# A change to a kernel

A Trainium2 kernel in raw Bass. Each change is traced through the code before it is run; then its result is given, and at the end why.

## The kernel

This version passes the check below. Parts that the changes do not touch are left out, as marked.

~~~python
import concourse.bass as bass
from concourse import mybir
from contextlib import ExitStack
def gnn_moe_program(nc, x, adj, nets, a_col, router, w1, w2, edges_row, edges_col, br, biases, gamma, beta, out):
    f32 = mybir.dt.float32
    f32r = mybir.dt.float32r
    i32 = mybir.dt.int32
    u32 = mybir.dt.uint32
    ALU = mybir.AluOpType
    ACT = mybir.ActivationFunctionType
    AX = mybir.AxisListType
    ACTIVATION, VECTOR = mybir.EngineType.Activation, mybir.EngineType.DVE
    P = 128
    B, N, D = x.shape
    C = N // P
    E = edges_row.shape[1]
    K = E // P
    H = 4
    DH = D // H
    X = br.shape[0]
    F = w1.shape[1] // X
    FC = F // P
    EW = F
    assert EW == FC * D
    TOP = 2
    ROWS = B * H
    G = 2
    NP = B // G
    T = G * C
    CAPACITY = float(-(-B * N * 5 // 4 // X))
    SLOPE = 0.2
    LN_EPS = 1e-5
    LOG_EPS = 1e-8
    LOW = -1e30
    ctx = ExitStack()
    with ctx:
        def sb(name, shape, dt=f32):
            return ctx.enter_context(nc.sbuf_tensor(name, shape, dt))
        def sem(name):
            return ctx.enter_context(nc.semaphore(name))
        x_sb = sb("x_sb", [P, B * N // P * D])
        v_sb = sb("v_sb", [P, B * K * D])
        uT_sb = v_sb
        nets_sb = sb("nets_sb", [P, 3 * D])
        w1_parts = sb("w1_parts", [P, 2 * X * EW], f32r)
        w2_sb = sb("w2_sb", [P, X * EW])
        gamma_sb = sb("gamma_sb", [P, D])
        beta_sb = sb("beta_sb", [P, D])
        router_sb = sb("router_sb", [P, X])
        br_sb = sb("br_sb", [B, X])
        biases_sb = sb("biases_sb", [X, F + D])
        adj_sb = sb("adj_sb", [P, C * N])
        a_sb = sb("a_sb", [P, 1])
        a_heads = sb("a_heads", [P, H])
# ... lines 55 to 70 left out
        before = sb("before", [P, K * E])
# ... lines 72 to 83 left out
        same = sb("same", [P, E + 1])
        start_low = sb("start_low", [P, E])
        is_last = sb("is_last", [P, E])
        stats = sb("stats", [P, 2 * T * 6])
        mean_var = sb("mean_var", [P, 2 * T * 2])
        var_eps = sb("var_eps", [P, 2 * T])
        rstd = sb("rstd", [P, 2 * T])
        minus_mean = sb("minus_mean", [P, 2 * T])
        shift = sb("shift", [P, 2 * T])
        z = sb("z", [P, 2 * T * D])
        z_hi = sb("z_hi", [P, 2 * T * D], f32r)
        z_lo = sb("z_lo", [P, 2 * T * D], f32r)
        gathered = sb("gathered", [P, 2 * G * 2 * E])
        q_low = sb("q_low", [P, 2 * G * E])
        act_q = sb("act_q", [P, 2 * G * E])
        av = sb("av", [P, 2 * G * K * D])
        target_hot, adj_pick = av[:, 0:K * N], av[:, K * N:2 * K * N]
        yT = sb("yT", [P, 2 * G * N])
        u = sb("u", [P, 2 * T * D])
        logits_e = sb("logits_e", [P, K * ROWS])
        scan = sb("scan", [ROWS, E])
        at_last = sb("at_last", [ROWS, E])
        seg_max = sb("seg_max", [ROWS, E])
        shifted = sb("shifted", [ROWS, E])
# ... lines 108 to 111 left out
        route = sb("route", [B, 18 * X])
        top_i = sb("top_i", [B, 8], u32)
        small = sb("small", [B, 16])
        spread_w = sb("spread_w", [B, B * 2 * TOP])
        expertT = sb("expertT", [X, (TOP + 1) * B])
        weight_bc = sb("weight_bc", [P, B * 2 * TOP])
        offsets_i = sb("offsets_i", [P, B * TOP], i32)
        b1_sel = sb("b1_sel", [P, FC * TOP * B])
        b2_mix = sb("b2_mix", [P, B])
        w1_sel = sb("w1_sel", [P, 2 * G * TOP * 2 * EW], f32r)
        w2_sel = gathered
        hT = sb("hT", [P, 2 * G * TOP * FC * N])
        sT = yT
        w1_sb = hT
        uT_hi, uT_lo = z_hi, z_lo
        centred = q_low
        psum = ctx.enter_context(nc.psum_tensor("psum", [P, 8 * 512], f32))
        banks = [psum[:, n * 512:(n + 1) * 512] for n in range(8)]
        XCH = 8
        s_edges, s_nets, s_adj, s_route_in, s_w1_in, s_w2_in = (sem(n) for n in (
            "s_edges", "s_nets", "s_adj", "s_route_in", "s_w1_in", "s_w2_in"))
        s_x = [sem(f"s_x_in{n}") for n in range(XCH)]
        s_const, s_ident, s_heads, s_prep, s_prep_pe, s_sorted, s_hots, s_adj_pe, s_adj_dve, s_log = (
            sem(n) for n in ("s_const", "s_ident", "s_heads", "s_prep", "s_prep_pe", "s_sorted", "s_hots",
                             "s_adj_pe", "s_adj_dve", "s_log"))
        s_same, s_mm = sem("s_same"), sem("s_mm")
        s_stats, s_mv, s_ve, s_rstd, s_z, s_zhi, s_zlo, s_G, s_gt, s_vp, s_vs, s_lr, s_e = (
            sem(n) for n in ("s_stats", "s_mv", "s_ve", "s_rstd", "s_z", "s_zhi", "s_zlo", "s_G", "s_gt",
                             "s_vp", "s_vs", "s_lr", "s_e"))
        s_sm, s_sm_pe, s_sm_act = sem("s_sm"), sem("s_sm_pe"), sem("s_sm_act")
        s_av, s_y, s_ys, s_o, s_x1, s_shift, s_u_dve, s_u_act, s_t, s_ut = (
            sem(n) for n in ("s_av", "s_y", "s_ys", "s_o", "s_x1", "s_shift", "s_u_dve", "s_u_act", "s_t", "s_ut"))
        s_rt, s_rt_pe, s_rt_act = sem("s_rt"), sem("s_rt_pe"), sem("s_rt_act")
        s_w1_hi, s_w1_lo, s_uhi, s_ulo, s_xb = (sem(n) for n in ("s_w1_hi", "s_w1_lo", "s_uhi", "s_ulo", "s_xb"))
        s_w1, s_w2, s_h, s_gelu, s_f, s_s, s_tr, s_c, s_res, s_out = (
            sem(n) for n in ("s_w1", "s_w2", "s_h", "s_gelu", "s_f", "s_s", "s_tr", "s_c", "s_res", "s_out"))
        block = ctx.enter_context(nc.Block())
        def live(n):
            return not isinstance(n, int) or 0 <= n < NP
        def turns(eng, lag, turn, first=0):
            head = max(lag + lag % 2, 2)
            for i in range(first, head):
                turn(i, i % 2)
            with eng.Fori(head // 2, NP // 2) as j:
                turn(2 * j, 0)
                turn(2 * j + 1, 1)
            for i in range(NP, NP + lag):
                turn(i, i % 2)
        def cut(t, b, width, at=0, n=None):
            return t[:, bass.ds(b * width + at, width if n is None else n)]
        def load_offsets(engine, n):
            _, values = nc.values_load_multi_w_load_instructions(
                offsets_i[0:1, bass.ds(n * G * TOP, G * TOP)], engines=[engine], min_val=0, max_val=(X - 1) * EW,
                skip_runtime_bounds_check_because="the offsets are clamped to the table where they are computed")
            return values
        W_LIN, W_VAL, W_OUT = (nets_sb[:, n * D:(n + 1) * D] for n in range(3))
        def layer_norm_scale(pool, n, s, done):
            var = cut(mean_var, s, 2 * T).rearrange("p (t k) -> p t k", k=2)[:, :, 1]
            nc.gpsimd.tensor_tensor(cut(var_eps, s, T), var, ln_eps[:, :], ALU.add).then_inc(s_ve, 1)
            pool.wait_ge(s_ve, done + n + 1)
            nc.gpsimd.tensor_tensor(cut(rstd, s, T), cut(var_eps, s, T), minus_half[:, :],
                                    ALU.pow).then_inc(s_rstd, 1)
        def statistics(src, s):
            for t in range(T):
                last = nc.vector.bn_stats(cut(stats, s, T * 6, t * 6, 6), src[:, t * D:(t + 1) * D])
            last.then_inc(s_stats, 1)
        def means(s):
            for t in range(T):
                last = nc.vector.bn_aggr(cut(mean_var, s, T * 2, t * 2, 2), cut(stats, s, T * 6, t * 6, 6))
            last.then_inc(s_mv, 1)
        def normed(dst, src, s, slots, done):
            for t in slots:
                last = nc.vector.tensor_scalar(dst[:, t * D:(t + 1) * D], src[:, t * D:(t + 1) * D],
                                               cut(mean_var, s, 2 * T, 2 * t, 1), cut(rstd, s, T, t, 1),
                                               ALU.subtract, ALU.mult)
            last.then_inc(done, 1)
        @block.sync
        def _(sp):
            step = B // XCH
            def load_x(n):
                sp.dma_start(x_sb[:, n * step * C * D:(n + 1) * step * C * D]
                             .rearrange("p (b k) -> p b k", b=step),
                             x[n * step:(n + 1) * step].rearrange("b (p c) d -> p b (c d)", p=P)
                             ).then_inc(s_x[n], 16)
            sp.dma_start(edges_row_i[:], edges_row[0].partition_broadcast(P)).then_inc(s_edges, 16)
            sp.dma_start(edges_col_i[:], edges_col).then_inc(s_edges, 16)
            load_x(0)
            sp.dma_start(nets_sb[:], nets).then_inc(s_nets, 16)
            sp.dma_start(a_sb[:], a_col).then_inc(s_nets, 16)
            sp.dma_start(adj_sb[:].rearrange("p (c m) -> p c m", c=C),
# ... lines 202 to 208 left out
            sp.dma_start(beta_sb[:], beta.partition_broadcast(P)).then_inc(s_route_in, 16)
            sp.dma_start(w1_sb[:, 0:X * EW], w1).then_inc(s_w1_in, 16)
            sp.dma_start(w2_sb[:], w2).then_inc(s_w2_in, 16)
            with sp.Fori(0, NP) as n:
# ... lines 213 to 215 left out
            sp.wait_ge(s_out, 16 * NP)
        @block.gpsimd
        def _(pool):
            nc.gpsimd.iota(count_row[:], [[1, N]], base=0, channel_multiplier=0,
                           allow_small_or_imprecise_dtypes=True).then_inc(s_const, 1)
            nc.gpsimd.iota(edge_col[:], [[P, K]], base=0, channel_multiplier=1,
                           allow_small_or_imprecise_dtypes=True).then_inc(s_const, 1)
            nc.gpsimd.iota(node_col[:], [[1, C]], base=0, channel_multiplier=C,
                           allow_small_or_imprecise_dtypes=True).then_inc(s_const, 1)
            nc.gpsimd.iota(node_row[:].rearrange("p (c n) -> p c n", c=C), [[1, C], [C, P]], base=0,
                           channel_multiplier=0, allow_small_or_imprecise_dtypes=True).then_inc(s_const, 1)
            nc.gpsimd.memset(log_eps[:], LOG_EPS).then_inc(s_const, 1)
            nc.gpsimd.memset(same[:], 0.0).then_inc(s_const, 1)
            nc.gpsimd.memset(a_heads[:], 0.0).then_inc(s_const, 1)
            nc.gpsimd.memset(ones[:], 1.0).then_inc(s_const, 1)
            nc.gpsimd.memset(minus_half[:], -0.5).then_inc(s_const, 1)
            nc.gpsimd.memset(minus_one[:], -1.0).then_inc(s_const, 1)
            nc.gpsimd.memset(ln_eps[:], LN_EPS).then_inc(s_const, 1)
            nc.gpsimd.memset(ident[:], 0.0).then_inc(s_ident, 1)
            pool.wait_ge(s_ident, 1)
            nc.gpsimd.affine_select(out=ident[:], in_=ident[:], compare_op=ALU.not_equal, fill=1.0, base=0,
                                    pattern=[[-1, P]], channel_multiplier=1).then_inc(s_ident, 1)
            pool.wait_ge(s_const, 11)
            def turn(n, s):
                pool.wait_ge(s_mv, n + 1)
                layer_norm_scale(pool, n, s, 0)
            turn(0, 0)
            pool.wait_ge(s_sorted, 2)
            for c in range(C):
                nc.gpsimd.tensor_scalar(cut(source_of, c, E), cut(sorted_row, 0, E), node_col[:, c:c + 1], None,
                                        ALU.is_equal).then_inc(s_hots, 1)
            turn(1, 1)
            for k in range(K):
                nc.gpsimd.tensor_scalar(cut(target_hot, k, N), count_row[:], sorted_col[:, 2 * k + 1:2 * k + 2],
                                        None, ALU.is_equal).then_inc(s_hots, 1)
            turns(pool, 0, turn, 2)
            for k in range(K):
                nc.gpsimd.tensor_scalar(cut(spread, k, N), node_row[:], sorted_col[:, 2 * k:2 * k + 1], None,
                                        ALU.is_equal).then_inc(s_hots, 1)
            pool.wait_ge(s_same, 1)
            nc.gpsimd.tensor_scalar(start_low[:], same[:, 0:E], -LOW, LOW, ALU.mult, ALU.add).then_inc(s_hots, 1)
            nc.gpsimd.tensor_scalar(is_last[:], same[:, 1:E + 1], -1.0, 1.0, ALU.mult,
                                    ALU.add).then_inc(s_hots, 1)
            pool.wait_ge(s_w1_hi, 1)
            nc.gpsimd.tensor_tensor(w1_parts[:, X * EW:2 * X * EW], w1_sb[:, 0:X * EW],
                                    w1_parts[:, 0:X * EW].bitcast(f32), ALU.subtract).then_inc(s_w1_lo, 1)
            def turn(n, s):
                pool.wait_ge(s_mv, NP + n + 1)
                if not isinstance(n, int) or n >= 2:
                    pool.wait_ge(s_u_act, n - 1)
                    pool.wait_ge(s_u_dve, n - 1)
                mean = cut(mean_var, s, 2 * T).rearrange("p (t k) -> p t k", k=2)[:, :, 0]
                nc.gpsimd.tensor_tensor(cut(minus_mean, s, T), mean, minus_one[:, :], ALU.mult).then_inc(s_mm, 1)
                layer_norm_scale(pool, n, s, NP)
                pool.wait_ge(s_rstd, NP + n + 1)
                nc.gpsimd.tensor_tensor(cut(shift, s, T), cut(minus_mean, s, T), cut(rstd, s, T),
                                        ALU.mult).then_inc(s_shift, 1)
            turns(pool, 0, turn)
            pool.wait_ge(s_route_in, 16 * 5)
            def turn(i, r):
                if live(i):
                    pool.wait_ge(s_uhi, i + 1)
                    nc.gpsimd.tensor_tensor(cut(uT_lo, r, G * N), cut(uT_sb, i, G * N),
                                            cut(uT_hi, r, G * N).bitcast(f32), ALU.subtract).then_inc(s_ulo, 1)
                if live(i - 4):
                    pool.wait_ge(s_mv, 2 * NP + i - 4 + 1)
                    layer_norm_scale(pool, i - 4, r, 2 * NP)
                if live(i):
                    pair = cut(x_sb, i, T * D).rearrange("p (t d) -> p t d", t=T)
                    nc.gpsimd.tensor_tensor(pair, pair, beta_sb[:].unsqueeze(1).to_broadcast([P, T, D]),
                                            ALU.add).then_inc(s_xb, 1)
            turns(pool, 4, turn)
        @block.scalar
        def _(act):
            nc.scalar.preload_act_table_set("natural_log_exp_and_others")
            act.wait_ge(s_const, 11)
            act.wait_ge(s_nets, 32)
            for h in range(H):
                nc.scalar.copy(a_heads[h * DH:(h + 1) * DH, h:h + 1],
                               a_sb[h * DH:(h + 1) * DH, :]).then_inc(s_heads, 1)
            act.wait_ge(s_prep_pe, 2)
            act.wait_ge(s_prep, PREP_GATHER)
            nc.scalar.copy(sorted_row[:], banks[6]).then_inc(s_sorted, 1)
            nc.scalar.copy(sorted_col[:], banks[7][:, 0:2 * K]).then_inc(s_sorted, 1)
            def turn(i, r):
                if live(i - 2):
                    n, s = i - 2, r
                    act.wait_ge(s_z, n + 1)
                    nc.scalar.copy(cut(z_hi, s, T * D), cut(z, s, T * D)).then_inc(s_zhi, 1)
                if live(i - 3):
                    n, s = i - 3, (r + 1) % 2
                    act.wait_ge(s_G, n + 1)
                    nc.scalar.copy(cut(gathered, s, G * 2 * E), psum[:, 2 * s * 512:(2 * s + G) * 512]
                                   ).then_inc(s_gt, 1)
                if live(i - 4):
                    n, s = i - 4, r
                    act.wait_ge(s_vp, n + 1)
                    nc.scalar.mul(cut(q_low, s, G * E), banks[4 + s], SLOPE)
                    nc.scalar.copy(cut(v_sb, n, G * K * D), banks[6]).then_inc(s_vs, 1)
            turns(act, 4, turn)
            act.wait_ge(s_adj_dve, 2)
            nc.scalar.activation(log_adj[:], adj_edge[:], ACT.Ln, bias=log_eps[:]).then_inc(s_log, 1)
            act.wait_ge(s_sm, SM_SHIFTED)
            nc.scalar.activation(expo[:], shifted[:], ACT.Exp).then_inc(s_sm_act, 1)
            act.wait_ge(s_w1_in, 16)
            nc.scalar.copy(w1_parts[:, 0:X * EW], w1_sb[:, 0:X * EW]).then_inc(s_w1_hi, 1)
            def turn(i, r):
                if live(i - 2):
                    n, s = i - 2, r
                    act.wait_ge(s_y, n + 1)
                    nc.scalar.copy(cut(yT, s, G * N), banks[s]).then_inc(s_ys, 1)
                if live(i - 8):
                    n, s = i - 8, r
                    act.wait_ge(s_t, n + 1)
                    for g in range(G):
                        last = nc.scalar.activation(cut(uT_sb, n, G * N, g * N, N),
                                                    banks[4 + s][:, g * N:(g + 1) * N], ACT.Copy,
                                                    accum_out=cut(usum, n, G, g, 1))
                    last.then_inc(s_ut, 1)
                if live(i - 6):
                    n, s = i - 6, r
                    act.wait_ge(s_shift, n + 1)
                    if isinstance(i, int) and i >= NP:
                        act.wait_ge(s_t, n - 1)
                    for c in range(C):
                        t = C + c
                        last = nc.scalar.activation(cut(u, s * T + t, D), cut(x_sb, n, T * D, t * D, D),
                                                    ACT.Identity, bias=cut(shift, s, T, t, 1),
                                                    scale=cut(rstd, s, T, t, 1))
                    last.then_inc(s_u_act, 1)
            turns(act, 8, turn)
            for n, (at, src) in enumerate(((0, 1), (3, 7))):
                act.wait_ge(s_rt, (RT_MAX1, RT_MAX2)[n])
                nc.scalar.activation(route[:, (src + 2) * X:(src + 3) * X], route[:, src * X:(src + 1) * X],
                                     ACT.Exp, bias=small[:, at:at + 1],
                                     accum_out=small[:, at + 1:at + 2]).then_inc(s_rt_act, 1)
            act.wait_ge(s_rt, RT_DIFF)
            nc.scalar.activation(small[:, 8:9], small[:, 7:8], ACT.Exp).then_inc(s_rt_act, 1)
            nc.scalar.preload_act_table(ACT.Gelu)
            def split_u(n, s):
                nc.scalar.copy(cut(uT_hi, s, G * N), cut(uT_sb, n, G * N)).then_inc(s_uhi, 1)
            def choose_w1(s, g, offsets):
                for k in range(TOP):
                    chosen = w1_parts[:].rearrange("p (h e) -> p h e", h=2)[:, :, bass.ds(offsets[g * TOP + k], EW)]
                    last = nc.scalar.copy(cut(w1_sel, (s * G + g) * TOP + k, 2 * EW)
                                          .rearrange("p (h e) -> p h e", h=2), chosen)
                last.then_inc(s_w1, 1)
            split_u(0, 0)
            act.wait_ge(s_w1_lo, 1)
            act.wait_ge(s_rt, RT_OFFSETS)
            offsets = load_offsets(ACTIVATION, 0)
            for g in range(G):
                choose_w1(0, g, offsets)
            act.wait_ge(s_rt, RT_B1)
            def turn(n, s):
                more = live(n + 1) and not (isinstance(n, int) and n == NP - 1)
                offsets = load_offsets(ACTIVATION, n + 1) if more else None
                for g in range(G):
                    act.wait_ge(s_h, G * n + g + 1)
                    for k in range(TOP):
                        for c in range(FC):
                            last = nc.scalar.activation(
                                cut(hT, ((s * G + g) * TOP + k) * FC + c, N),
                                banks[2 * g + k][:, c * N:(c + 1) * N], ACT.Gelu,
                                bias=b1_sel[:, bass.ds(n * G + g + (c * TOP + k) * B, 1)])
                    last.then_inc(s_gelu, 1)
                    if more:
                        if g == 0:
                            split_u(n + 1, (s + 1) % 2)
                        choose_w1((s + 1) % 2, g, offsets)
            for n in range(2):
                turn(n, n)
            with act.Fori(1, NP // 2 - 1) as j:
                turn(2 * j, 0)
                turn(2 * j + 1, 1)
# ... lines 391 to 393 left out
        def _(dve):
            prep = [0]
            def chain(ins, s, n, hold=True):
                n[0] += 1
                ins.then_inc(s, 1)
                if hold:
                    dve.wait_ge(s, n[0])
# ... lines 401 to 417 left out
                    chain(nc.vector.tensor_scalar(cut(placed, 2 * k + q, E), count_row[:], rank[:, k:k + 1],
                                                  edges_col_f[:, q * K + k:q * K + k + 1],
                                                  ALU.is_equal, ALU.mult), s_prep, prep, False)
            assert prep[0] == PREP_PLACED
            for k in range(K):
                chain(nc.vector.tensor_scalar(cut(place, k, E), count_row[:], rank[:, k:k + 1], None,
                                              ALU.is_equal), s_prep, prep, False)
            assert prep[0] == PREP_PLACE
            def turn(i, r):
                if isinstance(i, int) and i in (0, 2):
                    dve.wait_ge(s_x[i // 2], 16)
                if live(i - 1):
                    dve.wait_ge(s_stats, i)
                if live(i - 2):
                    n, s = i - 2, r
                    dve.wait_ge(s_rstd, n + 1)
                    normed(cut(z, s, T * D), cut(x_sb, n, T * D), s, range(T), s_z)
                if live(i - 1):
                    means((r + 1) % 2)
                if live(i):
                    statistics(cut(x_sb, i, T * D), r)
                if live(i - 2):
                    n, s = i - 2, r
                    dve.wait_ge(s_zhi, n + 1)
                    nc.vector.tensor_tensor(cut(z_lo, s, T * D), cut(z, s, T * D),
                                            cut(z_hi, s, T * D).bitcast(f32), ALU.subtract).then_inc(s_zlo, 1)
                if live(i - 4):
                    n, s = i - 4, r
                    dve.wait_ge(s_vs, n + 1)
                    nc.vector.tensor_tensor(cut(act_q, s, G * E), banks[4 + s], cut(q_low, s, G * E),
                                            ALU.max).then_inc(s_lr, 1)
            for i in range(2):
                turn(i, i)
            dve.wait_ge(s_prep_pe, 1)
            for c in range(C):
                chain(nc.vector.tensor_scalar(cut(gather, 2 * c + 1, E), banks[6][:, E:2 * E],
                                              node_col[:, c:c + 1], None, ALU.is_equal),
                      s_prep, prep, c == C - 1)
            for c in range(C):
                chain(nc.vector.scalar_tensor_tensor(
                    out=cut(gather, 2 * c, E), in0=banks[6][:, 0:E], scalar=node_col[:, c:c + 1],
                    in1=cut(gather, 2 * c + 1, E).bitcast(f32), op0=ALU.is_equal, op1=ALU.add),
                    s_prep, prep, False)
            assert prep[0] == PREP_GATHER
            for i in range(2, 4):
                turn(i, i % 2)
            dve.wait_ge(s_hots, C + K)
            dve.wait_ge(s_adj_pe, 1)
            nc.vector.tensor_tensor(adj_pick, banks[5], target_hot, ALU.mult).then_inc(s_adj_dve, 1)
            dve.wait_ge(s_adj_dve, 1)
            nc.vector.tensor_reduce(adj_edge[:], adj_pick.rearrange("p (k m) -> p k m", k=K),
                                    AX.X, ALU.add).then_inc(s_adj_dve, 1)
            nc.vector.tensor_tensor(same[:, 1:E], sorted_row[:, 1:E], sorted_row[:, 0:E - 1],
                                    ALU.is_equal).then_inc(s_same, 1)
            for n in range(2, XCH):
                dve.wait_ge(s_x[n], 16)
            turns(dve, 4, turn, 4)
            sm = [0]
            dve.wait_ge(s_e, NP)
            dve.wait_ge(s_log, 1)
            for k in range(K):
                chain(nc.vector.tensor_scalar(
                    cut(logits_e, k, ROWS).rearrange("p (b h) -> p b h", h=H),
                    banks[7][:, 0:B * K * H].rearrange("p (b k h) -> p k b h", k=K, h=H)[:, k],
                    log_adj[:, k:k + 1], None, ALU.add), s_sm, sm, False)
            assert sm[0] == SM_LOGITS
            dve.wait_ge(s_sm_pe, 1)
            dve.wait_ge(s_hots, C + 2 * K + 2)
            logits = banks[5][0:ROWS, 0:E]
            chain(nc.vector.tensor_tensor_scan(scan[:], start_low[0:ROWS], logits, LOW, ALU.add, ALU.max),
                  s_sm, sm)
            chain(nc.vector.tensor_tensor(at_last[:], scan[:], is_last[0:ROWS], ALU.mult), s_sm, sm)
            chain(nc.vector.tensor_tensor_scan(seg_max[:, ::-1], same[0:ROWS, E:0:-1], at_last[:, ::-1], 0.0,
                                               ALU.mult, ALU.add), s_sm, sm)
            chain(nc.vector.tensor_tensor(shifted[:], logits, seg_max[:], ALU.subtract), s_sm, sm, False)
            assert sm[0] == SM_SHIFTED
            dve.wait_ge(s_sm_act, 1)
# ... lines 495 to 506 left out
            def scaled(n, s, i):
                dve.wait_ge(s_shift, n + 1)
                if isinstance(i, int) and i >= NP:
                    dve.wait_ge(s_t, n - 1)
                for t in range(C):
                    last = nc.vector.tensor_scalar(cut(u, s * T + t, D), cut(x_sb, n, T * D, t * D, D),
                                                   cut(rstd, s, T, t, 1), cut(shift, s, T, t, 1),
                                                   ALU.mult, ALU.add)
                last.then_inc(s_u_dve, 1)
            def turn(i, r):
                if live(i - 3):
                    n, s = i - 3, (r + 1) % 2
                    pair = cut(x_sb, n, T * D)
                    dve.wait_ge(s_o, n + 1)
                    nc.vector.tensor_tensor(pair, banks[2 + s], pair, ALU.add).then_inc(s_x1, 1)
                if live(i):
                    if isinstance(i, int) and i == 2:
                        dve.wait_ge(s_y, 1)
                    weights = attn_e[:].rearrange("p (b k h) -> p (b k) h", b=B, k=K)
                    weights = weights[:, bass.ds(i * G * K, G * K)].unsqueeze(3)
                    nc.vector.tensor_tensor(
                        cut(av, r, G * K * D).rearrange("p (k h d) -> p k h d", k=G * K, h=H),
                        cut(v_sb, i, G * K * D).rearrange("p (k h d) -> p k h d", k=G * K, h=H),
                        weights.to_broadcast([P, G * K, H, DH]), ALU.mult).then_inc(s_av, 1)
                if live(i - 3):
                    dve.wait_ge(s_x1, i - 3 + 1)
                if live(i - 4):
                    dve.wait_ge(s_stats, NP + i - 4 + 1)
                if live(i - 6):
                    scaled(i - 6, r, i)
                if live(i - 3):
                    statistics(cut(x_sb, i - 3, T * D), (r + 1) % 2)
                if live(i - 4):
                    means(r)
            turns(dve, 6, turn)
            rt = [0]
            def col(n):
                return route[:, n * X:(n + 1) * X]
            def softmax(at, out_at, src, n_act):
                chain(nc.vector.tensor_reduce(small[:, at:at + 1], src, AX.X, ALU.max, negate=True),
                      s_rt, rt, False)
                dve.wait_ge(s_rt_act, n_act)
                chain(nc.vector.reciprocal(small[:, at + 2:at + 3], small[:, at + 1:at + 2]), s_rt, rt)
                chain(nc.vector.tensor_scalar(col(out_at + 2), col(out_at + 1), small[:, at + 2:at + 3], None,
                                              ALU.mult), s_rt, rt)
# ... lines 552 to 602 left out
            dve.wait_ge(s_w2_in, 16)
            def rows(i, r):
                if live(i - 3):
                    statistics(banks[6 + (r + 1) % 2], (r + 1) % 2)
                    dve.wait_ge(s_stats, 2 * NP + i - 3 + 1)
                if live(i - 4):
                    n, s = i - 4, r
                    dve.wait_ge(s_rstd, 2 * NP + n + 1)
                    dve.wait_ge(s_xb, n + 1)
                    if isinstance(n, int) and n == NP - 1:
# ... lines 613 to 629 left out
                if live(i - 3):
                    n, s = i - 3, (r + 1) % 2
                    dve.wait_ge(s_mv, 2 * NP + n + 1)
                    for t in range(T):
                        last = nc.vector.scalar_tensor_tensor(
                            out=cut(centred, s * T + t, D), in0=banks[6 + s][:, t * D:(t + 1) * D],
                            scalar=cut(mean_var, s, 2 * T, 2 * t, 1), in1=gamma_sb[:],
                            op0=ALU.subtract, op1=ALU.mult)
                    last.then_inc(s_c, 1)
            def turn(i, r):
                if live(i - 3):
                    dve.wait_ge(s_tr, i - 3 + 1)
                drain = isinstance(i, int) and i == NP
                if drain:
                    rows(i, r)
                if live(i - 2):
                    n, s = i - 2, r
                    dve.wait_ge(s_f, n + 1)
                    for g in range(G):
                        last = nc.vector.scalar_tensor_tensor(
                            out=cut(sT, s * G + g, N), in0=banks[4 + s][:, g * N:(g + 1) * N],
                            scalar=cut(b2_mix, n, G, g, 1), in1=cut(uT_sb, n, G * N, g * N, N),
                            op0=ALU.add, op1=ALU.add)
                    last.then_inc(s_s, 1)
                if not drain:
                    rows(i, r)
            turns(dve, 4, turn)
        @block.tensor
        def _(pe):
            def mm(out_, lhsT, rhs, start=True, stop=True):
                return nc.tensor.matmul(out_, lhsT, rhs, start=start, stop=stop)
            pe.wait_ge(s_const, 11)
            pe.wait_ge(s_prep, PREP_PLACED)
            for k in range(K):
                last = mm(banks[6], ones_r[:], cut(placed, k, 2 * E), k == 0, k == K - 1)
            last.then_inc(s_prep_pe, 1)
            pe.wait_ge(s_prep, PREP_PLACE)
            for j in range(K):
                for k in range(K):
                    last = mm(banks[7][:, 2 * j:2 * j + 2], cut(place, k, E, j * P, P),
                              edges_col_r[:].rearrange("p (q k) -> p k q", k=K)[:, k], k == 0, k == K - 1)
            last.then_inc(s_prep_pe, 1)
            pe.wait_ge(s_adj, 16)
            pe.wait_ge(s_hots, C)
            for k in range(K):
                for c in range(C):
                    last = mm(banks[5][:, k * N:(k + 1) * N], cut(source_of, c, E, k * P, P),
                              cut(adj_sb, c, N), c == 0, c == C - 1)
            last.then_inc(s_adj_pe, 1)
            pe.wait_ge(s_prep, PREP_GATHER)
            pe.wait_ge(s_nets, 32)
            pe.wait_ge(s_heads, H)
            def turn(i, r):
                if live(i - 2):
                    n, s = i - 2, r
                    pe.wait_ge(s_zlo, n + 1)
                    for g in range(G):
                        for c in range(C):
                            for part in (z_hi, z_lo):
                                last = mm(banks[2 * s + g], cut(part, s * T + g * C + c, D),
                                          cut(gather, c, 2 * E),
                                          c == 0 and part is z_hi, c == C - 1 and part is z_lo)
                    last.then_inc(s_G, 1)
                if live(i - 3):
                    n, s = i - 3, (r + 1) % 2
                    pe.wait_ge(s_gt, n + 1)
                    for g in range(G):
                        mm(banks[4 + s][:, g * E:(g + 1) * E], W_LIN, cut(gathered, s * G + g, 2 * E, 0, E))
                    if not isinstance(n, int) or n >= 1:
                        pe.wait_ge(s_vs, n)
                    for g in range(G):
                        for k in range(K):
                            last = mm(banks[6][:, (g * K + k) * D:(g * K + k + 1) * D],
                                      cut(gathered, s * G + g, 2 * E, E + k * P, P), W_VAL)
                    last.then_inc(s_vp, 1)
                if live(i - 4):
                    n, s = i - 4, r
                    pe.wait_ge(s_lr, n + 1)
                    for m in range(G * K):
                        last = mm(cut(banks[7], n, G * K * H, m * H, H), cut(act_q, s * G * K + m, P), a_heads[:])
                    last.then_inc(s_e, 1)
            for i in range(4):
                turn(i, i % 2)
            pe.wait_ge(s_adj_dve, 1)
            turns(pe, 4, turn, 4)
            pe.wait_ge(s_ident, 2)
            pe.wait_ge(s_sm, SM_LOGITS)
            for k in range(K):
                last = nc.tensor.transpose(banks[5][0:ROWS, k * P:(k + 1) * P], cut(logits_e, k, ROWS), ident[:])
            last.then_inc(s_sm_pe, 1)
            pe.wait_ge(s_sm, SM_ATTN)
            for k in range(K):
                last = nc.tensor.transpose(banks[5][:, k * ROWS:(k + 1) * ROWS], attn[:, k * P:(k + 1) * P],
                                           ident[0:ROWS, 0:ROWS])
            last.then_inc(s_sm_pe, 1)
            def turn(i, r):
                if live(i - 7):
                    n, s = i - 7, (r + 1) % 2
                    pe.wait_ge(s_u_dve, n + 1)
                    pe.wait_ge(s_u_act, n + 1)
                    for t in range(T):
                        last = nc.tensor.transpose(banks[4 + s][:, t * P:(t + 1) * P],
                                                   cut(u, s * T + t, D), ident[:])
                    last.then_inc(s_t, 1)
                if live(i - 1):
                    n, s = i - 1, (r + 1) % 2
                    pe.wait_ge(s_av, n + 1)
                    for g in range(G):
                        for k in range(K):
                            last = mm(banks[s][:, g * N:(g + 1) * N], cut(av, (s * G + g) * K + k, D),
                                      cut(spread, k, N), k == 0, k == K - 1)
                    last.then_inc(s_y, 1)
                if live(i - 2):
                    n, s = i - 2, r
                    pe.wait_ge(s_ys, n + 1)
                    if isinstance(n, int) and n == NP - 1:
                        pe.wait_ge(s_x1, n - 1)
                    for t in range(T):
                        last = mm(banks[2 + s][:, t * D:(t + 1) * D], cut(yT, s * T + t, P), W_OUT)
                    last.then_inc(s_o, 1)
            turns(pe, 7, turn)
            pe.wait_ge(s_route_in, 16 * 5)
            pe.wait_ge(s_ut, NP)
            mm(banks[6][0:B, 0:X], usum[:], router_sb[:]).then_inc(s_rt_pe, 1)
            pe.wait_ge(s_rt, RT_PROBS)
            mm(banks[7][0:B, 0:X], ones[0:B, 0:B], route[:, 4 * X:5 * X]).then_inc(s_rt_pe, 1)
            pe.wait_ge(s_rt, RT_SPREAD)
            mm(banks[7][:, 0:B * 2 * TOP], ones[0:B, :], spread_w[:]).then_inc(s_rt_pe, 1)
            pe.wait_ge(s_rt, RT_DENSE)
            for m in range(TOP + 1):
# ... lines 760 to 762 left out
            pe.wait_ge(s_rt, RT_TURNED)
            for c in range(FC):
                mm(banks[7][:, c * TOP * B:(c + 1) * TOP * B], biases_sb[:, c * P:(c + 1) * P], expertT[:, 0:TOP * B])
            mm(banks[7][:, FC * TOP * B:(FC * TOP + 1) * B], biases_sb[:, F:F + D],
               expertT[:, TOP * B:(TOP + 1) * B]).then_inc(s_rt_pe, 1)
            def turned_back(n, s):
                pe.wait_ge(s_s, n + 1)
                for t in range(T):
                    last = nc.tensor.transpose(banks[6 + s][:, t * P:(t + 1) * P], cut(sT, s * T + t, P), ident[:])
                last.then_inc(s_tr, 1)
            def turn(i, r):
                drain = isinstance(i, int) and i == NP
                for g in range(G):
                    if live(i):
                        n, s = i, r
                        pe.wait_ge(s_w1, G * n + g + 1)
                        if g == 0:
                            pe.wait_ge(s_ulo, n + 1)
                        if not isinstance(n, int) or n >= 1:
                            pe.wait_ge(s_gelu, G * (n - 1) + g + 1)
                        for k in range(TOP):
                            for c in range(FC):
                                m = (s * G + g) * TOP + k
                                for half, part in ((0, uT_hi), (0, uT_lo), (1, uT_hi)):
                                    last = mm(banks[2 * g + k][:, c * N:(c + 1) * N],
                                              cut(w1_sel, 2 * m + half, EW, c * P, P),
                                              cut(part, s * G + g, N),
                                              (half, part) == (0, uT_hi), half == 1)
                        last.then_inc(s_h, 1)
                    if live(i - 2) and g == 0 and not drain:
                        turned_back(i - 2, r)
                    if live(i - 1):
                        n, s = i - 1, (r + 1) % 2
                        if g == 0:
                            pe.wait_ge(s_w2, n + 1)
                        pe.wait_ge(s_gelu, G * n + g + 1)
                        for k in range(TOP):
                            for c in range(FC):
                                m = (s * G + g) * TOP + k
                                last = mm(banks[4 + s][:, g * N:(g + 1) * N], cut(w2_sel, m * FC + c, D),
                                          cut(hT, m * FC + c, N), k == 0 and c == 0,
                                          k == TOP - 1 and c == FC - 1)
                        if g == G - 1:
                            last.then_inc(s_f, 1)
                if drain:
                    turned_back(i - 2, r)
            turns(pe, 2, turn)
PREP_PLACED = 12
PREP_PLACE = 14
PREP_GATHER = 18
SM_LOGITS = 2
SM_SHIFTED = 6
SM_ATTN = 11
RT_MAX1 = 2
RT_PROBS = 4
RT_MAX2 = 8
RT_DIFF = 12
RT_SPREAD = 19
RT_OFFSETS = 22
RT_DENSE = 25
RT_TURNED = 26
RT_B1 = 27
def kernel(**inputs):
# ... lines 826 to 830 left out
    P = 128
    W1, b1, W2 = get["L0_ffn_W1"], get["L0_ffn_b1"], get["L0_ffn_W2"]
    X, D, F = W1.shape
    src, dst = get["L0_gnn_src"], get["L0_gnn_dst"]
    K = src.shape[0] // P
# ... lines 836 to 852 left out
    for name, a in arrays.items():
        a = np.ascontiguousarray(a)
        given[f"in_{name}"] = a
        args.append(nc.dram_tensor(f"in_{name}", a.shape, mybir.dt.from_np(a.dtype), kind="ExternalInput").ap())
    args.append(nc.dram_tensor("out_y", get["x"].shape, mybir.dt.float32, kind="ExternalOutput").ap())
# ... lines 858 to 861 left out
~~~

## The check

Each version is built for the chip and then run in the instruction-level simulator with its race detector on. The run must end, and the outputs must be finite and agree with the reference within bounds. A version can fail by a data race, a semaphore race, a deadlock, NaN or inf, wrong values, a read of memory that it has not written, or a refusal by the build. The simulator fills memory that was never written with NaN and refuses most reads of bytes that still belong to an earlier tile.

## Change 1, to the kernel above

~~~diff
--- before.py
+++ after.py
@@ -42,6 +42,8 @@
         v_sb = sb("v_sb", [P, B * K * D])
         uT_sb = v_sb
         nets_sb = sb("nets_sb", [P, 3 * D])
+        nets_hi = sb("nets_hi", [P, 2 * D], f32r)
+        nets_lo = sb("nets_lo", [P, 2 * D], f32r)
         w1_parts = sb("w1_parts", [P, 2 * X * EW], f32r)
         w2_sb = sb("w2_sb", [P, X * EW])
         gamma_sb = sb("gamma_sb", [P, D])
@@ -90,12 +92,13 @@
         rstd = sb("rstd", [P, 2 * T])
         minus_mean = sb("minus_mean", [P, 2 * T])
         shift = sb("shift", [P, 2 * T])
-        z = sb("z", [P, 2 * T * D])
+        w2_sel = sb("w2_sel", [P, 2 * G * TOP * FC * D])
+        z, act_q = w2_sel[:, 0:2 * T * D], w2_sel[:, 2 * T * D:2 * T * D + 2 * G * E]
         z_hi = sb("z_hi", [P, 2 * T * D], f32r)
         z_lo = sb("z_lo", [P, 2 * T * D], f32r)
-        gathered = sb("gathered", [P, 2 * G * 2 * E])
+        w1_sel = sb("w1_sel", [P, 2 * G * TOP * 2 * EW], f32r)
+        gathered_hi, gathered_lo = (w1_sel[:, n * 2 * G * 2 * E:(n + 1) * 2 * G * 2 * E] for n in range(2))
         q_low = sb("q_low", [P, 2 * G * E])
-        act_q = sb("act_q", [P, 2 * G * E])
         av = sb("av", [P, 2 * G * K * D])
         target_hot, adj_pick = av[:, 0:K * N], av[:, K * N:2 * K * N]
         yT = sb("yT", [P, 2 * G * N])
@@ -118,8 +121,6 @@
         offsets_i = sb("offsets_i", [P, B * TOP], i32)
         b1_sel = sb("b1_sel", [P, FC * TOP * B])
         b2_mix = sb("b2_mix", [P, B])
-        w1_sel = sb("w1_sel", [P, 2 * G * TOP * 2 * EW], f32r)
-        w2_sel = gathered
         hT = sb("hT", [P, 2 * G * TOP * FC * N])
         sT = yT
         w1_sb = hT
@@ -134,9 +135,9 @@
         s_const, s_ident, s_heads, s_prep, s_prep_pe, s_sorted, s_hots, s_adj_pe, s_adj_dve, s_log = (
             sem(n) for n in ("s_const", "s_ident", "s_heads", "s_prep", "s_prep_pe", "s_sorted", "s_hots",
                              "s_adj_pe", "s_adj_dve", "s_log"))
-        s_same, s_mm = sem("s_same"), sem("s_mm")
-        s_stats, s_mv, s_ve, s_rstd, s_z, s_zhi, s_zlo, s_G, s_gt, s_vp, s_vs, s_lr, s_e = (
-            sem(n) for n in ("s_stats", "s_mv", "s_ve", "s_rstd", "s_z", "s_zhi", "s_zlo", "s_G", "s_gt",
+        s_same, s_mm, s_nets_hi, s_nets_lo = (sem(n) for n in ("s_same", "s_mm", "s_nets_hi", "s_nets_lo"))
+        s_stats, s_mv, s_ve, s_rstd, s_z, s_zhi, s_zlo, s_G, s_ghi, s_glo, s_vp, s_vs, s_lr, s_e = (
+            sem(n) for n in ("s_stats", "s_mv", "s_ve", "s_rstd", "s_z", "s_zhi", "s_zlo", "s_G", "s_ghi", "s_glo",
                              "s_vp", "s_vs", "s_lr", "s_e"))
         s_sm, s_sm_pe, s_sm_act = sem("s_sm"), sem("s_sm_pe"), sem("s_sm_act")
         s_av, s_y, s_ys, s_o, s_x1, s_shift, s_u_dve, s_u_act, s_t, s_ut = (
@@ -164,7 +165,7 @@
                 offsets_i[0:1, bass.ds(n * G * TOP, G * TOP)], engines=[engine], min_val=0, max_val=(X - 1) * EW,
                 skip_runtime_bounds_check_because="the offsets are clamped to the table where they are computed")
             return values
-        W_LIN, W_VAL, W_OUT = (nets_sb[:, n * D:(n + 1) * D] for n in range(3))
+        W_OUT = nets_sb[:, 2 * D:3 * D]
         def layer_norm_scale(pool, n, s, done):
             var = cut(mean_var, s, 2 * T).rearrange("p (t k) -> p t k", k=2)[:, :, 1]
             nc.gpsimd.tensor_tensor(cut(var_eps, s, T), var, ln_eps[:, :], ALU.add).then_inc(s_ve, 1)
@@ -236,19 +237,26 @@
             nc.gpsimd.affine_select(out=ident[:], in_=ident[:], compare_op=ALU.not_equal, fill=1.0, base=0,
                                     pattern=[[-1, P]], channel_multiplier=1).then_inc(s_ident, 1)
             pool.wait_ge(s_const, 11)
-            def turn(n, s):
-                pool.wait_ge(s_mv, n + 1)
-                layer_norm_scale(pool, n, s, 0)
-            turn(0, 0)
+            def turn(i, r):
+                if live(i - 1):
+                    pool.wait_ge(s_mv, i - 1 + 1)
+                    layer_norm_scale(pool, i - 1, (r + 1) % 2, 0)
+                if live(i - 2):
+                    n, s = i - 2, r
+                    pool.wait_ge(s_zhi, n + 1)
+                    nc.gpsimd.tensor_tensor(cut(z_lo, s, T * D), cut(z, s, T * D),
+                                            cut(z_hi, s, T * D).bitcast(f32), ALU.subtract).then_inc(s_zlo, 1)
+            turn(1, 1)
             pool.wait_ge(s_sorted, 2)
             for c in range(C):
                 nc.gpsimd.tensor_scalar(cut(source_of, c, E), cut(sorted_row, 0, E), node_col[:, c:c + 1], None,
                                         ALU.is_equal).then_inc(s_hots, 1)
-            turn(1, 1)
+            turn(2, 0)
             for k in range(K):
                 nc.gpsimd.tensor_scalar(cut(target_hot, k, N), count_row[:], sorted_col[:, 2 * k + 1:2 * k + 2],
                                         None, ALU.is_equal).then_inc(s_hots, 1)
-            turns(pool, 0, turn, 2)
+            turn(3, 1)
+            turns(pool, 4, turn, 4)
             for k in range(K):
                 nc.gpsimd.tensor_scalar(cut(spread, k, N), node_row[:], sorted_col[:, 2 * k:2 * k + 1], None,
                                         ALU.is_equal).then_inc(s_hots, 1)
@@ -293,26 +301,27 @@
             for h in range(H):
                 nc.scalar.copy(a_heads[h * DH:(h + 1) * DH, h:h + 1],
                                a_sb[h * DH:(h + 1) * DH, :]).then_inc(s_heads, 1)
+            nc.scalar.copy(nets_hi[:], nets_sb[:, 0:2 * D]).then_inc(s_nets_hi, 1)
             act.wait_ge(s_prep_pe, 2)
             act.wait_ge(s_prep, PREP_GATHER)
             nc.scalar.copy(sorted_row[:], banks[6]).then_inc(s_sorted, 1)
             nc.scalar.copy(sorted_col[:], banks[7][:, 0:2 * K]).then_inc(s_sorted, 1)
             def turn(i, r):
+                if live(i - 4):
+                    n, s = i - 4, r
+                    act.wait_ge(s_G, n + 1)
+                    nc.scalar.copy(cut(gathered_hi, s, G * 2 * E), psum[:, 2 * s * 512:(2 * s + G) * 512]
+                                   ).then_inc(s_ghi, 1)
+                if live(i - 5):
+                    n, s = i - 5, (r + 1) % 2
+                    act.wait_ge(s_vp, n + 1)
+                    nc.scalar.mul(cut(q_low, s, G * E), banks[4 + s], SLOPE)
+                    nc.scalar.copy(cut(v_sb, n, G * K * D), banks[6]).then_inc(s_vs, 1)
                 if live(i - 2):
                     n, s = i - 2, r
                     act.wait_ge(s_z, n + 1)
                     nc.scalar.copy(cut(z_hi, s, T * D), cut(z, s, T * D)).then_inc(s_zhi, 1)
-                if live(i - 3):
-                    n, s = i - 3, (r + 1) % 2
-                    act.wait_ge(s_G, n + 1)
-                    nc.scalar.copy(cut(gathered, s, G * 2 * E), psum[:, 2 * s * 512:(2 * s + G) * 512]
-                                   ).then_inc(s_gt, 1)
-                if live(i - 4):
-                    n, s = i - 4, r
-                    act.wait_ge(s_vp, n + 1)
-                    nc.scalar.mul(cut(q_low, s, G * E), banks[4 + s], SLOPE)
-                    nc.scalar.copy(cut(v_sb, n, G * K * D), banks[6]).then_inc(s_vs, 1)
-            turns(act, 4, turn)
+            turns(act, 5, turn)
             act.wait_ge(s_adj_dve, 2)
             nc.scalar.activation(log_adj[:], adj_edge[:], ACT.Ln, bias=log_eps[:]).then_inc(s_log, 1)
             act.wait_ge(s_sm, SM_SHIFTED)
@@ -424,6 +433,17 @@
                                               ALU.is_equal), s_prep, prep, False)
             assert prep[0] == PREP_PLACE
             def turn(i, r):
+                if live(i - 4):
+                    n, s = i - 4, r
+                    dve.wait_ge(s_ghi, n + 1)
+                    nc.vector.tensor_tensor(cut(gathered_lo, s, G * 2 * E), psum[:, 2 * s * 512:(2 * s + G) * 512],
+                                            cut(gathered_hi, s, G * 2 * E).bitcast(f32),
+                                            ALU.subtract).then_inc(s_glo, 1)
+                if live(i - 5):
+                    n, s = i - 5, (r + 1) % 2
+                    dve.wait_ge(s_vs, n + 1)
+                    nc.vector.tensor_tensor(cut(act_q, s, G * E), banks[4 + s], cut(q_low, s, G * E),
+                                            ALU.max).then_inc(s_lr, 1)
                 if isinstance(i, int) and i in (0, 2):
                     dve.wait_ge(s_x[i // 2], 16)
                 if live(i - 1):
@@ -436,16 +456,6 @@
                     means((r + 1) % 2)
                 if live(i):
                     statistics(cut(x_sb, i, T * D), r)
-                if live(i - 2):
-                    n, s = i - 2, r
-                    dve.wait_ge(s_zhi, n + 1)
-                    nc.vector.tensor_tensor(cut(z_lo, s, T * D), cut(z, s, T * D),
-                                            cut(z_hi, s, T * D).bitcast(f32), ALU.subtract).then_inc(s_zlo, 1)
-                if live(i - 4):
-                    n, s = i - 4, r
-                    dve.wait_ge(s_vs, n + 1)
-                    nc.vector.tensor_tensor(cut(act_q, s, G * E), banks[4 + s], cut(q_low, s, G * E),
-                                            ALU.max).then_inc(s_lr, 1)
             for i in range(2):
                 turn(i, i)
             dve.wait_ge(s_prep_pe, 1)
@@ -459,6 +469,9 @@
                     in1=cut(gather, 2 * c + 1, E).bitcast(f32), op0=ALU.is_equal, op1=ALU.add),
                     s_prep, prep, False)
             assert prep[0] == PREP_GATHER
+            dve.wait_ge(s_nets_hi, 1)
+            nc.vector.tensor_tensor(nets_lo[:], nets_sb[:, 0:2 * D], nets_hi[:].bitcast(f32),
+                                    ALU.subtract).then_inc(s_nets_lo, 1)
             for i in range(2, 4):
                 turn(i, i % 2)
             dve.wait_ge(s_hots, C + K)
@@ -471,7 +484,7 @@
                                     ALU.is_equal).then_inc(s_same, 1)
             for n in range(2, XCH):
                 dve.wait_ge(s_x[n], 16)
-            turns(dve, 4, turn, 4)
+            turns(dve, 5, turn, 4)
             sm = [0]
             dve.wait_ge(s_e, NP)
             dve.wait_ge(s_log, 1)
@@ -678,10 +691,11 @@
             last.then_inc(s_adj_pe, 1)
             pe.wait_ge(s_prep, PREP_GATHER)
             pe.wait_ge(s_nets, 32)
+            pe.wait_ge(s_nets_lo, 1)
             pe.wait_ge(s_heads, H)
             def turn(i, r):
-                if live(i - 2):
-                    n, s = i - 2, r
+                if live(i - 3):
+                    n, s = i - 3, (r + 1) % 2
                     pe.wait_ge(s_zlo, n + 1)
                     for g in range(G):
                         for c in range(C):
@@ -690,20 +704,25 @@
                                           cut(gather, c, 2 * E),
                                           c == 0 and part is z_hi, c == C - 1 and part is z_lo)
                     last.then_inc(s_G, 1)
-                if live(i - 3):
-                    n, s = i - 3, (r + 1) % 2
-                    pe.wait_ge(s_gt, n + 1)
+                if live(i - 4):
+                    n, s = i - 4, r
+                    pe.wait_ge(s_glo, n + 1)
+                    products = ((nets_hi, gathered_hi), (nets_hi, gathered_lo), (nets_lo, gathered_hi))
                     for g in range(G):
-                        mm(banks[4 + s][:, g * E:(g + 1) * E], W_LIN, cut(gathered, s * G + g, 2 * E, 0, E))
+                        for m, (net, rows) in enumerate(products):
+                            mm(banks[4 + s][:, g * E:(g + 1) * E], net[:, 0:D], cut(rows, s * G + g, 2 * E, 0, E),
+                               m == 0, m == 2)
                     if not isinstance(n, int) or n >= 1:
                         pe.wait_ge(s_vs, n)
                     for g in range(G):
                         for k in range(K):
-                            last = mm(banks[6][:, (g * K + k) * D:(g * K + k + 1) * D],
-                                      cut(gathered, s * G + g, 2 * E, E + k * P, P), W_VAL)
+                            for m, (net, rows) in enumerate(products):
+                                last = mm(banks[6][:, (g * K + k) * D:(g * K + k + 1) * D],
+                                          cut(rows, s * G + g, 2 * E, E + k * P, P), net[:, D:2 * D],
+                                          m == 0, m == 2)
                     last.then_inc(s_vp, 1)
-                if live(i - 4):
-                    n, s = i - 4, r
+                if live(i - 5):
+                    n, s = i - 5, (r + 1) % 2
                     pe.wait_ge(s_lr, n + 1)
                     for m in range(G * K):
                         last = mm(cut(banks[7], n, G * K * H, m * H, H), cut(act_q, s * G * K + m, P), a_heads[:])
@@ -711,7 +730,7 @@
             for i in range(4):
                 turn(i, i % 2)
             pe.wait_ge(s_adj_dve, 1)
-            turns(pe, 4, turn, 4)
+            turns(pe, 5, turn, 4)
             pe.wait_ge(s_ident, 2)
             pe.wait_ge(s_sm, SM_LOGITS)
             for k in range(K):
~~~

### Trace

1. The hunks in order.
 - New f32r tiles `nets_hi`, `nets_lo`, each [P, 2D].
 - `z` and `act_q` become slices of a new `w2_sel`. `w1_sel` moves up, and `gathered_hi`/`gathered_lo` are slices of it. The `gathered` tile goes.
 - The old `w1_sel` and `w2_sel = gathered` definitions go.
 - Semaphores: `s_nets_hi`, `s_nets_lo` are new; `s_gt` becomes `s_ghi`, `s_glo`.
 - `W_LIN`, `W_VAL` go.
 - Pool: `turn` takes the scale at lag 1 and the `z_lo` subtract at lag 2; calls are turn 1, 2, 3, then `turns(pool, 4, turn, 4)`.
 - ACT: `nets_hi` copy; order is now gathered_hi (lag 4), q_low and v (lag 5), z_hi (lag 2); lag 5 overall.
 - DVE: gathered_lo (lag 4) and max (lag 5) come first, z_lo leaves, `nets_lo` is added, lag is 5.
 - PE: waits `s_nets_lo`; G at lag 3, three-product projections at lag 4, logits at lag 5.

2. Shapes. `PREP_GATHER - PREP_PLACE = 4 = 2C` gives C=2, N=256. `mm(banks[6], ..., 2 * E)` fills one bank with E=256, so K=2. D=128, G=2, T=4, H=4, F=256, FC=2. B is not printed; B=32 fits the x chunk waits, since pairs 0-1 use `s_x[0]` and 2-3 use `s_x[1]`. NP=16. `w2_sel` has 2·2·2·2·128=2048 columns; z takes 1024 and act_q 2·2·256=1024, an exact fit. `w1_sel` has 2·2·2·2·256=4096; each gathered half is 2·2·2·256=2048, exact. Space change per partition: +2 KiB nets, +8 KiB w2_sel, -4 z, -8 gathered, -4 act_q, so it shrinks by 6 KiB. The semaphore tuples have 14 names for 14 strings and 4 for 4, and three are added to about 67.

3. New operands. Is each product legal? `net[:, 0:D]` and `cut(rows, ...)` are both f32r, output at most 256 fp32 columns in one bank. The DVE `gathered_lo` subtract has one PSUM input and one SBUF input, within the one-PSUM-input rule on the Trainium skill's PSUM page. The Pool `z_lo` subtract touches only z, z_hi and z_lo, all SBUF, so the bar on GpSimd in PSUM is respected. Its f32r output has the same form as the Pool's `uT_lo` subtract. All tensor inputs start at partition 0.

4. Accumulation. In bank 4+s, g=0 runs m=0,1,2 with start at 0 and stop at 2 before g=1 starts. Could g=1's start spoil g=0? The start clears bits, not data, and g=0 is complete. Bank 6 groups are sequential too. The result is hi·hi + hi·lo + lo·hi, dropping only lo·lo, which is negligible.

5. nets. ACT waits `s_nets` 32 and then writes `nets_hi`; DVE waits `s_nets_hi` 1 before `nets_lo`; PE waits `s_nets_lo` 1, which covers both. ACT reaches the copy before any wait on prep, so DVE cannot stall there in a cycle.

6. Prologue. DVE turn 0: statistics(0). Turn 1: `s_stats` 1, means(0), `s_mv`=1. Pool turn(1,1): mv 1, slot (1+1)%2=0, rstd=1; lag 2 is dead. DVE finishes gather, ACT writes sorted, Pool makes `source_of`. DVE turn 2: rstd 1, z(0), means(1). Pool turn(2,0): mv 2, rstd=2, then `s_zhi` 1, which ACT gives in its turn 2 from z(0). Pool then makes `target_hot`, `s_hots`=4. DVE turn 3: rstd 2, z(1), means(2). Pool turn(3,1): mv 3, zhi 2, both available.
 Does DVE's `s_hots, C + K` block something Pool needs? Pool reaches 4 after turn 2, which needs only DVE turn 2. `s_adj_pe` comes from PE before its `s_nets_lo` wait and its turns. PE turn 3 then waits `s_zlo` 1, given by Pool turn 2. It closes.

7. Trip counts. For lag 5, head = 6: DVE and PE run 4,5, then 6..15, then 16..20; ACT runs 0..5 first. In the symbolic body the smallest i-5 is 1. Pool with lag 4: head 4, no static trips, 4..15, then 16..19. rstd pairs are i-1 for 1..16, all 16; zlo pairs are i-2 for 2..17, all 16.

8. Steady deadlock, trip i=8. DVE first waits ghi of pair 4: ACT turn 8's first act, needing G(4), PE turn 7's first act, needing zlo(4), Pool turn 6, needing zhi(4), ACT turn 6. DVE then waits vs(3): ACT turn 8, needing vp(3), PE turn 7, needing glo(3), DVE turn 7's first act, and vs(2), ACT turn 7. rstd(6) is Pool turn 7's first act, from means(6) in DVE turn 7. ACT's last wait, z(6), is DVE turn 8, whose prior needs were met by earlier ACT acts of that turn. PE turn 8 waits zlo(5), glo(4), vs(3), lr(3), all from turns at or before 8. No cycle. The drain has the same relations with dead parts dropped.

9. SBUF slot reuse, pair n to n+2.
 - z: DVE writes z(n+2) in turn n+4 after waiting ghi(n), which follows G(n), which follows Pool's and ACT's reads through zlo(n).
 - z_hi(n+2): ACT turn n+4 waited G(n) first. This depends on the new order putting the `i - 4` block above `i - 2`, and it does.
 - z_lo(n+2): Pool waits zhi(n+2), which follows G(n).
 - gathered_hi(n+2): ACT turn n+6, after vp(n) in turn n+5; vp(n) follows glo(n), so DVE's read is also done.
 - gathered_lo(n+2): DVE waits ghi(n+2), behind vp(n).
 - q_low(n+2): ACT waits vp(n+2), PE turn n+6, after PE waited lr(n) in turn n+5.
 - act_q(n+2): DVE waits vs(n+2), behind vp(n+2), behind logits(n) on PE, whose matmuls complete in program order by the skill's TensorE page.
 - rstd(n+2): Pool waits mv(n+2), issued after normed(n+1) on DVE, a strict FIFO.

10. PSUM. Banks 2s, 2s+1: ACT reads, DVE reads only after `s_ghi`, and PE writes G(n+2) in turn n+5 after glo(n) in turn n+4. Bank 4+s: ACT's mul, then DVE's max after vs(n); PE rewrites it in turn n+6 after lr(n). Bank 6: PE waits `s_vs, n`; for pair 0 it has waited glo(0), behind ghi(0), behind ACT's sorted copies. Bank 5 held adjacency: its first new write is pair 1 in PE turn 5, after `pe.wait_ge(s_adj_dve, 1)`. While DVE reads bank pair s, ACT may read 4+s', 6 or the other pair, so no bank is shared.

11. Aliases into later phases. ACT writes `w1_sel` only after the lag-5 loop waited vp(15), which covers all gathered readers and writers. Printed lines do not show the `w2_sel` writer (lines 613 to 629 are left out), but a DVE writer sits behind `dve.wait_ge(s_e, NP)`, after the last act_q read and all z reads. Phase 2 PE writes to banks 0-3 follow glo(15) on PE itself.

12. The riskiest access is the z_hi/z_lo rewrite now that the Pool engine subtracts; it is closed by ACT's `act.wait_ge(s_G, n + 1)` ahead of the z_hi copy and Pool's `pool.wait_ge(s_zhi, n + 1)`. No fault was found on the printed lines; what remains is the unseen w2 selection and hidden aliases. A pass is forecast.

Verdict before the run: it passes the check (chance of passing: 90 in 100).

### Result

The version passed the check.

## Why change 1 passed

A near version deadlocked:

~~~text
DeadlockException: Deadlock detected!
simulate(): machine quiescent with 47 timeline(s) still parked — deadlock:
  core 0 I-1082: parked on SemWait { wait: SyncWait { sync_type: semaphore, id: 139, ant_name: Some("s_vs"), wait_mode: sem_ge_imm, wait_value: Some(1), wait_reg: None }, receive_overhead_ns: 7 }
  core 0 I-154: parked on SemWait { wait: SyncWait { sync_type: semaphore, id: 129, ant_name: Some("s_mv"), wait_mode: sem_ge_reg, wait_value: None, wait_reg: Some("Pool_tmp_151") }, receive_overhead_ns: 35 }
[cut]
~~~

From that version to this one:

~~~diff
--- before.py
+++ after.py
@@ -313,8 +313,4 @@
                     nc.scalar.copy(cut(gathered_hi, s, G * 2 * E), psum[:, 2 * s * 512:(2 * s + G) * 512]
                                    ).then_inc(s_ghi, 1)
-                if live(i - 2):
-                    n, s = i - 2, r
-                    act.wait_ge(s_z, n + 1)
-                    nc.scalar.copy(cut(z_hi, s, T * D), cut(z, s, T * D)).then_inc(s_zhi, 1)
                 if live(i - 5):
                     n, s = i - 5, (r + 1) % 2
@@ -322,4 +318,8 @@
                     nc.scalar.mul(cut(q_low, s, G * E), banks[4 + s], SLOPE)
                     nc.scalar.copy(cut(v_sb, n, G * K * D), banks[6]).then_inc(s_vs, 1)
+                if live(i - 2):
+                    n, s = i - 2, r
+                    act.wait_ge(s_z, n + 1)
+                    nc.scalar.copy(cut(z_hi, s, T * D), cut(z, s, T * D)).then_inc(s_zhi, 1)
             turns(act, 5, turn)
             act.wait_ge(s_adj_dve, 2)
~~~

The easiest place to break is the order of ACT's three blocks against the DVE's. In one turn the DVE first waits `dve.wait_ge(s_vs, n + 1)` for pair i-5 and only later makes z of pair i-2. ACT must therefore release `s_vs` before it waits on that z. It does: the `i - 5` block stands above `act.wait_ge(s_z, n + 1)`.

The near version had these two blocks swapped. At turn 5, ACT waits for `s_z` to reach 4 (pair 3). The DVE makes z of pair 3 in turn 5, but behind its wait for `s_vs` to reach 1. ACT's increment of `s_vs` lies behind its own `s_z` wait, so the two close a cycle.

The message shows a wait on `s_vs` with value 1. It likely belongs to the DVE's max or to PE's `pe.wait_ge(s_vs, n)` for pair 1, since both wait for 1 and the message names neither. Pool's register wait on `s_mv` is likely for 5, because means of pair 4 come later in the same DVE turn.

The rule comes from the code and the message: in-order engines must not each place the other's needed increment behind their own wait.

The trace in hindsight. The forecast was right. Step 8 decided it: it traced vs(3) in ACT's turn ahead of z(6), noting "whose prior needs were met by earlier ACT acts of that turn". That is exactly what the near version loses. Step 12 instead ranks the z_hi/z_lo rewrite as riskiest; step 9 closes that reuse soundly.

Step 2 is false in one number: "added to about 67". The old code declares 70 semaphores, and with three more there are 73.

Step 11 rested partly on left-out lines for the `w2_sel` writer. The pass settles that doubt, and the one about hidden aliases, for the simulator only; a chip run was not run.

To carry over. When software-pipeline blocks are reordered or given new lags, compare the per-turn order of waits and increments on each pair of engines at the first turn where all blocks are live. An engine must release what its partner waits for before it waits on what that partner makes later in the turn.
